# A change to a kernel

A Trainium2 kernel in raw Bass. Each change is traced through the code before it is run; then its result is given, and at the end why.

## The inputs

The reference program's inputs, by name, type and shape:

~~~text
x: float32 [5000, 128]
src: int32 [85000]
dst: int32 [85000]
L0_gnn_W: float32 [128, 128]
L0_gnn_b: float32 [128]
L1_gnn_W_edge: float32 [128, 256]
L1_gnn_W_node: float32 [128, 128]
L1_gnn_b_node: float32 [128]
L2_gnn_W1: float32 [128, 128]
L2_gnn_a_src1: float32 [16, 8]
L2_gnn_a_dst1: float32 [16, 8]
L2_gnn_b1: float32 [128]
L2_gnn_W2: float32 [128, 128]
L2_gnn_a_src2: float32 [16, 8]
L2_gnn_a_dst2: float32 [16, 8]
L2_gnn_b2: float32 [128]
L3_gnn_Wq: float32 [128, 128]
L3_gnn_bq: float32 [128]
L3_gnn_Wk: float32 [128, 128]
L3_gnn_bk: float32 [128]
L3_gnn_Wv: float32 [128, 128]
L3_gnn_bv: float32 [128]
L3_gnn_Wskip: float32 [128, 128]
L3_gnn_bskip: float32 [128]
~~~

## The kernel

This version passes the check below. Parts that the changes do not touch are left out, as marked.

~~~python
from contextlib import ExitStack
import concourse.bass as bass
from concourse import mybir
F32 = mybir.dt.float32
BF16 = mybir.dt.bfloat16
I32 = mybir.dt.int32
ALU = mybir.AluOpType
ACT = mybir.ActivationFunctionType
AX = mybir.AxisListType
P = 128
G = 8
RING = 4
# ... lines 13 to 18 left out
class Count:
    def __init__(self, sem, per=1, by=1):
        self.sem, self.per, self.by, self.base = sem, per, by, 0
    def __call__(self, r, k=None):
        return self.sem, (r * self.per + (self.per if k is None else k + 1)) * self.by + self.base
    def close(self, rounds):
        self.base += rounds * self.per * self.by
class Place:
# ... lines 27 to 29 left out
    def plus(self, d):
        at = self.k + d
        return Place(self.i + at // RING, at % RING, self.g + d, self.n)
    def has(self, d):
        return not isinstance(self.g, int) or 0 <= self.g + d < self.n
def sweep(eng, n, turn, early=0, late=0):
    head = -(-late // RING) if late else 1
    last = (n - early) // RING
    for p in range(-early, head * RING):
        turn(Place(p // RING, p % RING, p, n))
    with eng.Fori(head, last) as i:
        for k in range(RING):
            turn(Place(i, k, i * RING + k, n))
    for p in range(last * RING, n + late):
        turn(Place(p // RING, p % RING, p, n))
def program(nc, x, src, dst, w0, b0, w_edge, w_node, b_node, w1, as1, ad1, b1, w2, as2, ad2, b2,
            wq, bq, wk, bk, wv, bv, wskip, bskip, out):
    N, D = x.shape
    E = src.shape[0]
    T = -(-E // P)
    NB = -(-N // P)
    NP = NB * P
    STEPS = T + NB - 1
# ... lines 53 to 59 stand in the diff
    Q_SCALE = float(D // HEADS3) ** -0.5
    DH = D + HEADS1
    assert D == P and NB % G == 0 and REST and NG * G == STEPS and NG % RING == 0
    first_drams = {h: nc.dram_tensor(f"first_dram{h}", [SP_ * h, P], F32, kind="Internal").ap()
# ... lines 64 to 69 stand in the diff
    ctx = ExitStack()
    with ctx:
        def sb(name, shape, dt=F32):
            return ctx.enter_context(nc.sbuf_tensor(name, shape, dt))
# ... lines 74 to 80 stand in the diff
        nodeS = sb("nodeS", [P, NB, HEADS1])
        deg = sb("deg", [P, NB, 1])
        srcT = sb("srcT", [P, SP_], I32)
        slotT = sb("slotT", [P, SP_], BF16)
        lastT = sb("lastT", [P, SP_], BF16)
        fresh = sb("fresh", [P, SP_ // G])
        ahead = sb("ahead", [P, SP_ // G, G], BF16)
# ... lines 88 to 97 stand in the diff
        wbuf = sb("wbuf", [P, 3, 4 * D])
        bias = sb("bias", [P, 8, D])
        srcI = sb("srcI", [P, RING, G], I32)
        O = sb("O", [P, 2, G, P])
        Ob = sb("Ob", [P, RING, G, P], BF16)
        Ot = sb("Ot", [P, RING, G, P], BF16)
        V = sb("V", [P, 2, G, DH])
# ... lines 105 to 123 left out
        psT = ctx.enter_context(nc.psum_tensor("psT", [P, G, P], BF16))
        psD = ctx.enter_context(nc.psum_tensor("psD", [P, G, P], F32))
        psS = ctx.enter_context(nc.psum_tensor("psS", [P, 512], F32))
        psA = ctx.enter_context(nc.psum_tensor("psA", [P, G, 256], F32))
        def top(ap):
            return ap.bitcast(BF16)[..., 1::2]
        def wide(ap, n):
            return ap.unsqueeze(len(ap.shape)).to_broadcast([*ap.shape, n])
        def heads(ap, h):
            return ap.rearrange("p g (h c) -> p g h c", h=h)
        def at_block(t, b, w):
            return t[:, bass.ds(b, 1), 0:w].rearrange("p o w -> p (o w)")
        def at_part(t, b, part):
            return t[:, bass.ds(b, 1), part, :].rearrange("p o w -> p (o w)")
        apart_sem = sem("apart")
        def apart(eng):
            eng.sem_inc(apart_sem, 1)
        reg_sets = {}
        def loaded(eng, which, table, g, n, most, of=None):
            if (eng.engine, which) not in reg_sets:
                reg_sets[eng.engine, which] = [eng.alloc_register(f"{which}_{j}") for j in range(n)]
# ... lines 145 to 160 stand in the diff
            inverse, normed, flip2, lhs2, made2, kept, part0, rest1, part1, part2, selfsum, selfmax, seeded, lowered, \
            powered, made3, skipped = (
                Count(sem(name)) for name in (
# ... lines 164 to 167 left out
        stored = [Count(sem(f"stored{r}"), 1, 16) for r in range(SLOTS)]
        out_sem = sem("out_stored")
        load_sem, c_sem = sem("load"), sem("const")
# ... lines 171 to 174 left out
        row = [work[0:1, k * 1024:(k + 1) * 1024] for k in range(2, 5)]
        flatA = psA[:, :, :].rearrange("p g w -> p (g w)")
# ... lines 177 to 181 left out
        iota_i = sb("iota_i", [P, P], I32)
# ... lines 183 to 196 left out
        with nc.Block() as block:
# ... lines 198 to 219 left out
            def _(eng):
# ... lines 221 to 226 left out
                eng.memset(ident[:, :], 0.0).then_inc(c_sem, 1)
                eng.memset(hmask[:, :], 1.0).then_inc(c_sem, 1)
                for k, value in enumerate((0.0, 1.0, -BIG)):
                    eng.memset(consts[:, k, :], value).then_inc(c_sem, 1)
                eng.wait_ge(c_sem, 8)
                eng.affine_select(out=ident[:, :], in_=ident[:, :], compare_op=ALU.not_equal, fill=1.0,
                                  base=0, pattern=[[-1, P]], channel_multiplier=1).then_inc(c_sem, 1)
                eng.affine_select(out=hmask[:, :], in_=hmask[:, :], compare_op=ALU.is_ge, fill=0.0,
                                  base=0, pattern=[[-(D // HEADS1), HEADS1]], channel_multiplier=1).then_inc(c_sem, 1)
                eng.wait_ge(c_sem, 10)
                eng.affine_select(out=hmask[:, :], in_=hmask[:, :], compare_op=ALU.is_ge, fill=0.0,
                                  base=D // HEADS1 - 1, pattern=[[D // HEADS1, HEADS1]],
                                  channel_multiplier=-1).then_inc(c_sem, 1)
                eng.iota(iota_i[:, :], pattern=[[1, P]], base=0, channel_multiplier=0).then_inc(c_sem, 1)
                eng.iota(sidx_i[:, :], pattern=[[P, SC]], base=0, channel_multiplier=1).then_inc(c_sem, 1)
                eng.iota(rowi[1][:, 0:T], pattern=[[1, T]], base=0, channel_multiplier=0).then_inc(c_sem, 1)
# ... lines 243 to 249 stand in the diff
                eng.memset(lastmax[:, :, :, :], 0.0).then_inc(c_sem, 1)
                eng.memset(lastmax1[:, :, :, :], 0.0).then_inc(c_sem, 1)
                eng.tensor_copy(sidx[:, 0, :], sidx_i[:, :]).then_inc(c_sem, 1)
                eng.tensor_copy(row[2][:, 0:T], rowi[1][:, 0:T]).then_inc(c_sem, 1)
                eng.memset(ones_row[:, :], 1.0).then_inc(c_sem, 1)
                eng.wait_ge(load_sem, 16 * 28)
                for k in range(4):
                    eng.tensor_scalar(adiag[:, k, :], hmask[:, :], acol[:, k:k + 1], None, ALU.mult).then_inc(c_sem, 1)
# ... lines 258 to 267 left out
        with nc.Block() as block:
            @block.vector
            def _(eng):
                count = 0
                def do(op, *a, **k):
                    nonlocal count
                    if count:
                        eng.wait_ge(prepared, count)
                    op(*a, **k).then_inc(prepared, 1)
                    count += 1
# ... lines 278 to 293 left out
                do(eng.tensor_copy, acc[:, 0:2, 0:D], psN[:, 4:6, :])
                marks["w1 w2"] = count
                for k, slot in enumerate((W1R, W2R)):
                    do(eng.tensor_copy, WG[k][:, 0:D], wraw[:, slot, :])
# ... lines 298 to 304 stand in the diff
                eng.wait_ge(fetched, 16 * 2 * SC)
                do(eng.tensor_copy, src_f, rows[1].bitcast(I32))
                marks["src"] = count
                do(eng.tensor_copy, dst_f, rows[0].bitcast(I32))
# ... lines 309 to 314 left out
                do(eng.tensor_scalar, first_r[:, :, 1:P], last_r[:, :, 0:P - 1], -BIG, None, ALU.mult)
                marks["first"] = count
                eng.wait_ge(tables_turned, SRC)
                do(eng.tensor_copy, srcT[:, :], psN[:, 0:SC, :].rearrange("p c s -> p (c s)"))
                marks["src out"] = count
# ... lines 320 to 332 stand in the diff
                marks["fresh row"] = count
                eng.wait_ge(tables_turned, SLOTS_)
                do(eng.tensor_copy, slotT[:, :], psN[:, 0:SC, :].rearrange("p c s -> p (c s)"))
# ... lines 336 to 360 left out
            def _(eng):
                eng.wait_ge(prepared, marks["steps"])
                for c in range(SC):
                    for n, of in enumerate((e_rows, s_rows)):
                        eng.indirect_dma_start(
                            out=rows[n][:, c, :].bitcast(I32), out_offset=None, in_=of,
                            in_offset=bass.IndirectOffsetOnAxis(ap=tb_i[:, 0, c:c + 1], axis=0),
                        ).then_inc(fetched, 16)
            @block.tensor
            def _(eng):
                def spread_row(of, n):
                    for a in range(0, n, 512):
                        z = min(n, a + 512)
                        ins = eng.matmul(vall[0][:, a:z], ones_row[0:1, :], of[:, a:z], start=True, stop=True)
                    ins.then_inc(spread, 1)
                def turn(of):
                    for c in range(SC):
                        ins = eng.transpose(psN[:, c, :], of[:, c, :], ident[:, :])
                    ins.then_inc(tables_turned, 1)
                eng.wait_ge(prepared, marks["tile row"])
                spread_row(row[0], T)
                for k, slot in enumerate((W0, WEA, WEB, WN, W1R, W2R)):
                    ins = eng.transpose(psN[:, k, :], wraw[:, slot, :], ident[:, :])
                ins.then_inc(weights_turned, 1)
                eng.wait_ge(prepared, marks["w1 w2"])
                for k in range(2):
                    ins = eng.matmul(psS[:, 64 * k:64 * k + 2 * HEADS1], acc[:, k, 0:D],
# ... lines 388 to 429 left out
        def flip_y(eng, n, c):
            for g in range(H):
                ins = eng.transpose(n.turned[:, g, :], n.Y[:, g, :], ident[:, :])
            ins.then_inc(c.sem, 1)
        def product(eng, n, w, c):
            for g in range(H):
                ins = eng.matmul(n.ps[:, g, 0:w.shape[1]], n.YT[:, g, :], w, start=True, stop=True)
# ... lines 437 to 487 left out
        def close(counts, rounds):
            for c in counts:
                c.close(rounds)
# ... lines 491 to 493 left out
                def _(eng):
                    for unit in units(6):
                        if n := unit(0):
                            norm_total(eng, n)
                        if n := unit(1):
                            row_slot_free(eng, n)
                            norm_centre(eng, n)
                        if n := unit(3):
                            norm_spread(eng, n)
                        if n := unit(5):
                            norm_scale(eng, n)
                @block.scalar
                def _(eng):
                    for unit in units(6):
                        if n := unit(0):
                            eng.copy(n.at(acc), const(0, DH)).then_inc(cleared.sem, 1)
                        if n := unit(2):
                            norm_square(eng, n)
                        if n := unit(4):
                            norm_root(eng, n)
                @block.sync
                def _(eng):
                    for u in range(UNITS):
                        n = Unit(u)
                        store_rows(eng, n, table, n.Y, normed)
# ... lines 519 to 587 left out
                def _(eng):
                    for u in range(UNITS):
                        n = Unit(u)
                        store_rows(eng, n, table, n.R, kept)
# ... lines 592 to 640 left out
                def _(eng):
                    for unit in units(7):
                        if n := unit(0):
                            copy_turned(eng, n, flip, lhs)
                        if n := unit(2):
                            norm_square(eng, n)
                        if n := unit(3):
                            norm_root(eng, n)
                        if n := unit(5):
                            copy_turned(eng, n, flip2, lhs2)
                        if n := unit(6):
                            gat_rows(eng, n)
# ... lines 653 to 669 left out
                def _(eng):
                    for u in range(UNITS):
                        n = Unit(u)
                        store_rows(eng, n, table, n.R, kept)
# ... lines 674 to 711 left out
        def self_and_sums(eng, n):
            c = D // HEADS1
            of = n.at(acc)[:, :, 0:DH].rearrange("p g (h c) -> p g h c", h=HEADS1)
# ... lines 715 to 745 left out
                def _(eng):
                    self_shares_exp(eng)
                    for unit in units(5):
                        if n := unit(1):
                            eng.wait_ge(*lowered(n.u))
                            eng.activation(n.Y2, n.Y2, ACT.Exp).then_inc(powered.sem, 1)
                        if n := unit(3):
                            copy_turned(eng, n, flip2, lhs2)
                        if n := unit(4):
                            gat_rows(eng, n)
                @block.tensor
                def _(eng):
                    for unit in units(5):
                        if n := unit(3):
                            slot_free(eng, n, kept)
                            eng.wait_ge(*normed(n.u))
                            flip_y(eng, n, flip2)
                        if n := unit(4):
                            eng.wait_ge(*lhs2(n.u))
                            product(eng, n, WG[1], made2)
                @block.sync
                def _(eng):
                    for u in range(UNITS):
                        n = Unit(u)
                        store_rows(eng, n, table, n.R, kept)
# ... lines 771 to 838 left out
                def _(eng):
                    for u in range(UNITS):
                        n = Unit(u)
                        store_rows(eng, n, table, n.R, kept)
# ... lines 843 to 849 left out
                def _(eng):
                    for u in range(UNITS):
                        n = Unit(u)
                        slot_free(eng, n, xnew)
                        weighted_mean(eng, n, HEADS3, ALU.max, SOFTMAX_EPS)
                        eng.wait_ge(*mean(n.u))
                        eng.tensor_tensor(n.at(X), n.at(X), n.Y, ALU.add).then_inc(xnew.sem, 1)
                @block.sync
                def _(eng):
                    eng.wait_ge(*xnew(UNITS - 1))
                    eng.dma_start(out[0:FULL * P, :].rearrange("(b p) f -> p b f", p=P), X[:, 0:FULL, :]).then_inc(out_sem, 16)
                    eng.dma_start(out[FULL * P:N, :], X[0:REST, FULL, :]).then_inc(out_sem, 16)
                    eng.wait_ge(out_sem, 32)
            close((own, denom, mean, xnew), UNITS)
        def fetch_groups(eng, n, table, release):
            tables_stored(eng)
            def turn(p):
                eng.wait_ge(*release(p.g - RING))
                eng.wait_ge(*index(p.g))
                apart(eng)
                for j in range(G):
                    eng.indirect_dma_start(
                        out=GT[:, p.k, j, 0:table.shape[1]], out_offset=None, in_=table,
                        in_offset=bass.IndirectOffsetOnAxis(ap=srcI[:, p.k, j:j + 1], axis=0),
                    ).then_inc(ring_rows[p.k].sem, 16)
            sweep(eng, n, turn)
        def copy_index(eng, p):
# ... lines 877 to 888 stand in the diff
                           skip_group_check=True)
        def add_group(eng, p, w):
            b = loaded(eng, "block", blk, p.g, 1, NB - 1, G)
# ... lines 892 to 953 stand in the diff
                            eng.wait_ge(*prodded(a.g))
                            eng.wait_ge(*sums(a.g - 2))
                            eng.activation(V[:, a.q, :, 0:D], prod[:, :, :], ACT.Relu).then_inc(values.sem, 1)
                    sweep(eng, NG, turn, early=RING)
                @block.vector
# ... lines 959 to 972 stand in the diff
                            eng.tensor_tensor(prod[:, :, :], psD[:, :, :], GT[:, a.k, :, 0:D], ALU.add).then_inc(prodded.sem, 1)
                    sweep(eng, NG, turn, early=1, late=1)
                @block.tensor
                def _(eng):
# ... lines 977 to 993 stand in the diff
                            eng.wait_ge(*values(p.g))
                            eng.wait_ge(*onehot32(p.g))
                            eng.wait_ge(*added(p.g - 1))
                            place = loaded(eng, "places", blk_rel, p.g, G, G - 1)
                            zero_places(eng, D)
                            for j in range(G):
                                to = psA[:, bass.ds(place[j], 1), 0:D].rearrange("p o w -> p (o w)")
                                ins = eng.matmul(to, O[:, p.q, j, :], V[:, p.q, j, 0:D], start=False, stop=j == G - 1,
# ... lines 1002 to 1030 stand in the diff
                eng.wait_ge(*nmax(p.g - 2))
                eng.copy(lastmax2[:, p.q, :, h:h + 1], lastT[:, bass.ds(p.g * G, G)].unsqueeze(2)).then_inc(flagged.sem, 1)
                eng.wait_ge(*newMed(p.g - 2))
                eng.copy(by_step(reset[:, p.q, 0, 0:HG]), ahead[:, bass.ds(p.g, 1), :].to_broadcast([P, h, G]))
                eng.copy(by_step(reset[:, p.q, 1, 0:HG]), back[:, bass.ds(p.g, 1), :].to_broadcast([P, h, G]))\
                   .then_inc(resets.sem, 1)
            def act_note(eng, p):
# ... lines 1038 to 1040 left out
                for j in range(G):
                    if j:
                        eng.wait_ge(*noted(p.g, j - 1))
                    else:
                        eng.wait_ge(*noted(p.g - 1))
                    apart(eng)
                    eng.copy(at_block(nodeM, b[j], h), by_step(newM[:, p.q, 0:HG])[:, :, j]).then_inc(noted.sem, 1)
            def act_rescale(eng, p):
                eng.wait_ge(*drop(p.g))
                eng.wait_ge(*scaled(p.g - 2))
                eng.activation(resc[:, p.q, 0:h], diff[:, p.q, 0:h], ACT.Exp).then_inc(rescale.sem, 1)
            def act_weight(eng, p):
                eng.wait_ge(*bound(p.g))
# ... lines 1054 to 1074 stand in the diff
                eng.wait_ge(*lastmaxed(p.g - 1))
                eng.transpose(logT, lg[:, p.q, 0:HG], ident[:, :]).then_inc(logitT.sem, 1)
            def pe_segT(eng, p):
                eng.wait_ge(*segmax(p.g))
                if HG < P:
# ... lines 1080 to 1086 stand in the diff
                for j in range(G):
                    for n, part in enumerate((top(lastmax[:, p.q, j, 0:h + 1]), top(lastmax1[:, p.q, j, 0:h + 1]),
                                              lastmax2[:, p.q, j, 0:h + 1])):
                        ins = eng.matmul(maxima[:, j, :], Ob[:, p.k, j, :], part, start=n == 0, stop=n == 2)
                ins.then_inc(nmax.sem, 1)
            def pe_maxedge(eng, p):
                eng.wait_ge(*newM2ed(p.g))
                for j in range(G):
                    new = top(newM[:, p.q, 0:HG]).rearrange("p (h g) -> p h g", g=G)[:, :, j]
                    for n, part in enumerate((new, top(newM1[:, p.q, j, 0:h]), newM2[:, p.q, j, 0:h])):
# ... lines 1097 to 1120 stand in the diff
                if gat:
                    eng.tensor_tensor(by_head(lg2[:, 0:HG]), dst_logits, GT[:, p.k, :, D:D + h], ALU.add)\
                       .then_inc(prodded.sem, 1)
                else:
                    eng.tensor_tensor(prod[:, :, :], psD[:, :, :], GT[:, p.k, :, 0:D], ALU.mult).then_inc(prodded.sem, 1)
            def dve_logit(eng, p):
                eng.wait_ge(*prodded(p.g))
                eng.wait_ge(*belowed(p.g - 2))
                if gat:
                    eng.scalar_tensor_tensor(out=lg[:, p.q, 0:HG], in0=lg2[:, 0:HG], scalar=0.2, in1=lg2[:, 0:HG],
                                             op0=ALU.mult, op1=ALU.max).then_inc(logit.sem, 1)
                else:
                    eng.tensor_reduce(lg[:, p.q, 0:HG], prod[:, :, :].rearrange("p g (h c) -> p (g h) c", h=h), AX.X,
                                      ALU.add).then_inc(logit.sem, 1)
# ... lines 1135 to 1140 left out
            def dve_lastmax(eng, p):
# ... lines 1142 to 1144 left out
                of, rest = lastmax[:, p.q, :, 0:h], lastmax1[:, p.q, :, 0:h]
# ... lines 1146 to 1184 left out
            def dve_below(eng, p):
                eng.wait_ge(*maxedge(p.g))
                eng.wait_ge(*weight(p.g - 2))
                eng.tensor_tensor(by_head(below[:, p.q, 0:HG]), by_head(lg[:, p.q, 0:HG]), edge_max, ALU.subtract)\
                   .then_inc(belowed.sem, 1)
                eng.wait_ge(*belowed(p.g))
                eng.tensor_scalar(below[:, p.q, 0:HG], below[:, p.q, 0:HG], 0.0, None, ALU.min).then_inc(bound.sem, 1)
            def dve_values(eng, p):
                eng.wait_ge(*weight(p.g))
                v = V[:, p.q, :, 0:VW].rearrange("p g (h c) -> p g h c", h=h)
# ... lines 1195 to 1211 stand in the diff
                    fetch_groups(eng, NG, table, values)
# ... lines 1213 to 1219 stand in the diff
                @block.scalar
                def _(eng):
                    def turn(p):
                        if p.has(RING):
# ... lines 1224 to 1231 stand in the diff
                            act_weight(eng, p)
                            if gat:
                                act_note(eng, p)
                            act_onehot32(eng, p)
                    sweep(eng, NG, turn, early=RING)
                @block.tensor
                def _(eng):
                    def turn(p):
                        if p.has(0):
# ... lines 1241 to 1248 stand in the diff
                            pe_maxedge(eng, p)
                        if p.has(1):
                            pe_segT(eng, p.plus(1))
                        if not gat and p.has(2):
# ... lines 1253 to 1255 left out
                    sweep(eng, NG, turn, early=2, late=1)
                @block.vector
                def _(eng):
                    tables_stored(eng)
# ... lines 1260 to 1267 stand in the diff
                            if p.has(1):
                                dve_prod(eng, p.plus(1))
                            if p.has(0):
# ... lines 1271 to 1289 left out
                        if p.has(0):
                            dve_below(eng, p)
                        if p.has(1):
                            dve_lastmax(eng, p.plus(1))
# ... lines 1294 to 1302 stand in the diff
        T0, T1, T2, T3, T4 = tables
        norm_phase(T0)
        with nc.Block() as block:
            @block.vector
            def _(eng):
                eng.wait_ge(first_stored, 16 * (HEADS1 + HEADS3))
                eng.memset(GT[:, :, :, D:D + 1], 1.0)
# ... lines 1310 to 1338 left out
~~~

## The check

Each version is built for the chip and then run in the instruction-level simulator with its race detector on. The run must end, and the outputs must be finite and agree with the reference within bounds. A version can fail by a data race, a semaphore race, a deadlock, NaN or inf, wrong values, a read of memory that it has not written, or a refusal by the build. The simulator fills memory that was never written with NaN and refuses most reads of bytes that still belong to an earlier tile.

## Change 1, to the kernel above

~~~diff
--- before.py
+++ after.py
@@ -53,7 +53,6 @@
     NG = -(-STEPS // G)
     SC = -(-(NG * G) // P)
     SP_ = SC * P
-    PLACES, STRIDE = 9, 170
     FULL, REST = N // P, N % P
     UNITS = NB // H
     HEADS1, HEADS3 = as1.shape[0], 2
@@ -64,6 +63,7 @@
                    for h in (HEADS1, HEADS3)}
     dst_pad = nc.dram_tensor("dst_pad", [(T + 1) * P], I32, kind="Internal").ap()
     src_pad = nc.dram_tensor("src_pad", [(T + 1) * P], I32, kind="Internal").ap()
+    hot_drams = [nc.dram_tensor(name, [NG * P, G * P], BF16, kind="Internal").ap() for name in ("onehots", "onehots_turned")]
     block_dram = nc.dram_tensor("block_dram", [SP_], I32, kind="Internal").ap()
     tables = [nc.dram_tensor(f"table{i}", [NP, w], F32, kind="Internal").ap()
               for i, w in enumerate((D, D, D + HEADS1, D + HEADS1, 2 * D))]
@@ -74,7 +74,7 @@
         def sem(name):
             return ctx.enter_context(nc.semaphore(name))
         X = sb("X", [P, NB, D])
-        acc = sb("acc", [P, NB + PLACES, DH])
+        acc = sb("acc", [P, NB + G, DH])
         nodeQ = sb("nodeQ", [P, NB, 3, D], BF16)
         nodeD = sb("nodeD", [P, NB, 3, HEADS1], BF16)
         nodeM = sb("nodeM", [P, NB, HEADS1])
@@ -88,10 +88,10 @@
         back = sb("back", [P, SP_ // G, G], BF16)
         blk = sb("blk", [1, SP_], I32)
         blk_rel = sb("blk_rel", [1, SP_], I32)
-        blk_off = sb("blk_off", [1, SP_], I32)
         ident = sb("ident", [P, P])
         identb = sb("identb", [P, P], BF16)
-        iotab = sb("iotab", [P, P], BF16)
+        iota = sb("iota", [P, P])
+        stageD = sb("stageD", [P, 2, G, 3 * HEADS1], BF16)
         zerob = sb("zerob", [1, 512], BF16)
         GT = sb("GT", [P, RING, G, 2 * D])
         consts = sb("consts", [P, 3, 1])
@@ -145,16 +145,19 @@
             regs = reg_sets[eng.engine, which]
             eng.load(regs, table[0:1, bass.ds(g * (of or n), n)])
             return [eng.snap(r, min_val=0, max_val=most) for r in regs]
-        index, onehot, onehot32, turned, onehotT, toedge, prodded, logit, logitT, segmax, segT, flagged, lastmaxed, \
+        index, staged, onehot, onehot32, turned, onehotT, toedge, prodded, logit, logitT, segmax, segT, flagged, lastmaxed, \
             lastmax1ed, lastmax2ed, nmax, pens, tmaxed, resets, carried, forward, newMed, newM1ed, newM2ed, drop, rescale, noted, \
             maxedge, belowed, bound, weight, values, sums, scaled, added = credited = [
                 Count(sem(name)) for name in (
-                    "index", "onehot", "onehot32", "turned", "onehotT", "toedge", "prodded", "logit", "logitT", "segmax",
+                    "index", "staged", "onehot", "onehot32", "turned", "onehotT", "toedge", "prodded", "logit", "logitT", "segmax",
                     "segT", "flagged", "lastmaxed", "lastmax1ed", "lastmax2ed", "nmax", "pens", "tmaxed", "resets", "carried",
                     "forward", "newMed", "newM1ed", "newM2ed", "drop", "rescale", "noted", "maxedge", "belowed", "bound",
                     "weight", "values", "sums", "scaled", "added")]
-        noted.per = G
+        noted.per = added.per = G
         ring_rows = [Count(sem(f"rows{r}"), 1, 16 * G) for r in range(RING)]
+        ring_hot = [Count(sem(f"hot{r}"), 1, 16) for r in range(RING)]
+        ring_hotT = [Count(sem(f"hotT{r}"), 1, 16) for r in range(RING)]
+        iota_laid = sem("iota_laid")
         ring_first = [Count(sem(f"first{r}"), 1, 16) for r in range(RING)]
         whole, whole_exp = Count(sem("whole"), 9), Count(sem("whole_exp"), 2)
         degrees, own, denom, mean, cleared, flip, lhs, made, biased, xnew, total, centred, squared, variance, spread_, root, \
@@ -243,7 +246,7 @@
             @block.vector
             def _(eng):
                 eng.wait_ge(c_sem, 14)
-                eng.tensor_copy(iotab[:, :], iota_i[:, :]).then_inc(c_sem, 1)
+                eng.tensor_copy(iota[:, :], iota_i[:, :]).then_inc(c_sem, 1)
                 eng.tensor_copy(identb[:, :], ident[:, :]).then_inc(c_sem, 1)
                 eng.memset(zerob[:, :], 0.0).then_inc(c_sem, 1)
                 eng.memset(newM[:, :, :], -BIG).then_inc(c_sem, 1)
@@ -298,7 +301,7 @@
                 for k, slot in enumerate((WKR, WVR, WQR, WSR)):
                     do(eng.tensor_copy, WX[:, k * D:(k + 1) * D], wraw[:, slot, :])
                 do(eng.tensor_scalar, bias[:, 6, :], bias[:, 6, :], Q_SCALE, None, ALU.mult)
-                do(eng.memset, acc[:, NB:NB + PLACES, :], 0.0)
+                do(eng.memset, acc[:, NB:NB + G, :], 0.0)
                 eng.wait_ge(weights_turned, 2)
                 for k in range(2):
                     do(eng.tensor_copy, WG[k][:, D:D + 2 * HEADS1], psS[:, 64 * k:64 * k + 2 * HEADS1])
@@ -320,13 +323,6 @@
                 eng.wait_ge(block_loaded, 16)
                 blk_g, rel_g = (t[:, :].rearrange("p (g j) -> p g j", j=G) for t in (blk, blk_rel))
                 do(eng.tensor_tensor, rel_g, blk_g, blk_g[:, :, 0:1].to_broadcast([1, SP_ // G, G]), ALU.subtract)
-                do(eng.tensor_copy, row[0][:, 0:SP_], blk_rel[:, :])
-                do(eng.tensor_scalar, row[1][:, 0:SP_], row[0][:, 0:SP_], 3.0, 2.0, ALU.is_ge, ALU.mult)
-                do(eng.scalar_tensor_tensor, out=row[1][:, 0:SP_], in0=row[0][:, 0:SP_], scalar=float(STRIDE),
-                   in1=row[1][:, 0:SP_], op0=ALU.mult, op1=ALU.add)
-                do(eng.tensor_scalar, row[0][:, 0:SP_], row[0][:, 0:SP_], 6.0, 2.0, ALU.is_ge, ALU.mult)
-                do(eng.tensor_tensor, row[1][:, 0:SP_], row[1][:, 0:SP_], row[0][:, 0:SP_], ALU.add)
-                do(eng.tensor_copy, blk_off[:, :], row[1][:, 0:SP_])
                 do(eng.tensor_copy, row[0][:, 0:SP_], blk[:, :])
                 do(eng.memset, row[1][:, 0:1], 1.0)
                 do(eng.tensor_tensor, row[1][:, 1:SP_], row[0][:, 1:SP_], row[0][:, 0:SP_ - 1], ALU.not_equal)
@@ -877,12 +873,21 @@
             if not (isinstance(p.i, int) and p.i <= 0):
                 eng.wait_ge(*ring_rows[p.k](p.i - 1))
             eng.copy(srcI[:, p.k, :], srcT[:, bass.ds(p.g * G, G)]).then_inc(index.sem, 1)
-        def one_hot(eng, out_, p):
-            return eng.tensor_tensor(out_, iotab[:, :].unsqueeze(1).to_broadcast([P, G, P]),
-                                     wide(slotT[:, bass.ds(p.g * G, G)], P), ALU.is_equal)
+        def load_hots(eng, p, rows_free, turned_free):
+            for c in rows_free:
+                eng.wait_ge(*c(p.g - RING))
+                apart(eng)
+            eng.dma_start(Ob[:, p.k, :, :], hot_drams[0][bass.ds(p.g * P, P), :].rearrange("p (g e) -> p g e", g=G))\
+               .then_inc(ring_hot[p.k].sem, 16)
+            for c in turned_free:
+                eng.wait_ge(*c(p.g - RING))
+                apart(eng)
+            eng.dma_start(Ot[:, p.k, :, :], hot_drams[1][bass.ds(p.g * P, P), :].rearrange("p (g e) -> p g e", g=G))\
+               .then_inc(ring_hotT[p.k].sem, 16)
         def rows_closed(n):
             for k in range(RING):
-                ring_rows[k].close(len(range(k, n, RING)))
+                for c in (ring_rows, ring_hot, ring_hotT):
+                    c[k].close(len(range(k, n, RING)))
         def zero_places(eng, w):
             for a in range(0, G, 2):
                 eng.matmul(psA[:, a:a + 2, 0:w], zerob[0:1, 0:P], zerob[0:1, 0:2 * w], start=True, stop=False,
@@ -892,62 +897,100 @@
             a = acc[:, bass.ds(b[0], G), 0:w]
             eng.wait_ge(*sums(p.g))
             eng.wait_ge(*added(p.g - 1))
-            eng.tensor_tensor(a, a, psA[:, :, 0:w], ALU.add).then_inc(added.sem, 1)
+            eng.tensor_tensor(a, a, psA[:, :, 0:w], ALU.add).then_inc(added.sem, G)
         def sum_pass(table):
             w = D + 1
             with nc.Block() as block:
                 @block.gpsimd
                 def _(eng):
                     fetch_groups(eng, NG, table, sums)
+                @block.sync
+                def _(eng):
+                    def turn(p):
+                        eng.wait_ge(*onehot(p.g))
+                        apart(eng)
+                        eng.dma_start(hot_drams[0][bass.ds(p.g * P, P), :].rearrange("p (g e) -> p g e", g=G), Ob[:, p.k, :, :])\
+                           .then_inc(ring_hot[p.k].sem, 16)
+                        eng.wait_ge(*onehotT(p.g))
+                        apart(eng)
+                        eng.dma_start(hot_drams[1][bass.ds(p.g * P, P), :].rearrange("p (g e) -> p g e", g=G), Ot[:, p.k, :, :])\
+                           .then_inc(ring_hotT[p.k].sem, 16)
+                    sweep(eng, NG, turn)
+                    for k in range(RING):
+                        eng.wait_ge(*ring_hot[k](NG // RING - 1))
+                        eng.wait_ge(*ring_hotT[k](NG // RING - 1))
                 @block.scalar
                 def _(eng):
                     def turn(p):
                         if p.has(RING):
                             copy_index(eng, p.plus(RING))
+                        if p.has(1):
+                            a = p.plus(1)
+                            eng.wait_ge(*onehot(a.g))
+                            eng.wait_ge(*sums(a.g - 2))
+                            eng.copy(O[:, a.q, :, :], Ob[:, a.k, :, :]).then_inc(onehot32.sem, 1)
+                            eng.wait_ge(*turned(a.g))
+                            if not (isinstance(a.i, int) and a.i <= 0):
+                                eng.wait_ge(*ring_hotT[a.k](a.i - 1))
+                            eng.copy(Ot[:, a.k, :, :], psT[:, :, :]).then_inc(onehotT.sem, 1)
                     sweep(eng, NG, turn, early=RING)
                 @block.vector
                 def _(eng):
                     tables_stored(eng)
+                    eng.tensor_copy(psS[:, 0:P], iota[:, :]).then_inc(iota_laid, 1)
+                    eng.wait_ge(iota_laid, 1)
+                    def turn(p):
+                        if p.has(2):
+                            a = p.plus(2)
+                            eng.wait_ge(*turned(a.g - RING))
+                            eng.wait_ge(*onehot32(a.g - RING))
+                            if not (isinstance(a.i, int) and a.i <= 0):
+                                eng.wait_ge(*ring_hot[a.k](a.i - 1))
+                            eng.tensor_tensor(Ob[:, a.k, :, :], psS[:, 0:P].unsqueeze(1).to_broadcast([P, G, P]),
+                                              wide(slotT[:, bass.ds(a.g * G, G)], P), ALU.is_equal).then_inc(onehot.sem, 1)
+                        if p.has(-1):
+                            add_group(eng, p.plus(-1), w)
+                    sweep(eng, NG, turn, early=2, late=1)
+                @block.tensor
+                def _(eng):
                     def turn(p):
                         if p.has(1):
                             a = p.plus(1)
-                            eng.wait_ge(*sums(a.g - 2))
-                            one_hot(eng, O[:, a.q, :, :], a).then_inc(onehot32.sem, 1)
-                        if p.has(-1):
-                            add_group(eng, p.plus(-1), w)
-                    sweep(eng, NG, turn, early=1, late=1)
-                @block.tensor
-                def _(eng):
-                    def turn(p):
-                        eng.wait_ge(*ring_rows[p.k](p.i))
-                        eng.wait_ge(*onehot32(p.g))
-                        eng.wait_ge(*added(p.g - 1))
-                        place = loaded(eng, "places", blk_rel, p.g, G, G - 1)
-                        zero_places(eng, w)
-                        for j in range(G):
-                            to = psA[:, bass.ds(place[j], 1), 0:w].rearrange("p o w -> p (o w)")
-                            ins = eng.matmul(to, O[:, p.q, j, :], GT[:, p.k, j, 0:w], start=False, stop=j == G - 1,
-                                             skip_group_check=True)
-                        ins.then_inc(sums.sem, 1)
-                    sweep(eng, NG, turn)
-            close((index, onehot32, sums, added), NG)
+                            eng.wait_ge(*onehot(a.g))
+                            eng.wait_ge(*onehotT(a.g - 1))
+                            for j in range(G):
+                                ins = eng.transpose(psT[:, j, :], Ob[:, a.k, j, :], identb[:, :])
+                            ins.then_inc(turned.sem, 1)
+                        if p.has(0):
+                            eng.wait_ge(*ring_rows[p.k](p.i))
+                            eng.wait_ge(*onehot32(p.g))
+                            eng.wait_ge(*added(p.g - 1))
+                            place = loaded(eng, "places", blk_rel, p.g, G, G - 1)
+                            zero_places(eng, w)
+                            for j in range(G):
+                                to = psA[:, bass.ds(place[j], 1), 0:w].rearrange("p o w -> p (o w)")
+                                ins = eng.matmul(to, O[:, p.q, j, :], GT[:, p.k, j, 0:w], start=False, stop=j == G - 1,
+                                                 skip_group_check=True)
+                            ins.then_inc(sums.sem, 1)
+                    sweep(eng, NG, turn, early=1)
+            close((index, onehot, turned, onehotT, onehot32, sums, added), NG)
             rows_closed(NG)
         def mlp_pass(table):
             with nc.Block() as block:
                 @block.gpsimd
                 def _(eng):
                     fetch_groups(eng, NG, table, prodded)
+                @block.sync
+                def _(eng):
+                    sweep(eng, NG, lambda p: load_hots(eng, p, (onehot32,), (toedge,)))
                 @block.scalar
                 def _(eng):
                     def turn(p):
                         if p.has(1):
                             a = p.plus(1)
-                            eng.wait_ge(*onehot(a.g))
+                            eng.wait_ge(*ring_hot[a.k](a.i))
                             eng.wait_ge(*sums(a.g - 2))
-                            eng.copy(O[:, a.q, :, :], Ob[:, a.q, :, :]).then_inc(onehot32.sem, 1)
-                            eng.wait_ge(*turned(a.g))
-                            eng.wait_ge(*toedge(a.g - 2))
-                            eng.copy(Ot[:, a.q, :, :], psT[:, :, :]).then_inc(onehotT.sem, 1)
+                            eng.copy(O[:, a.q, :, :], Ob[:, a.k, :, :]).then_inc(onehot32.sem, 1)
                         if p.has(RING):
                             copy_index(eng, p.plus(RING))
                         if p.has(1):
@@ -959,14 +1002,10 @@
                 def _(eng):
                     tables_stored(eng)
                     def turn(p):
-                        if p.has(1):
-                            a = p.plus(1)
-                            eng.wait_ge(*turned(a.g - 2))
-                            eng.wait_ge(*onehot32(a.g - 2))
-                            one_hot(eng, Ob[:, a.q, :, :], a).then_inc(onehot.sem, 1)
                         if p.has(-1):
                             add_group(eng, p.plus(-1), D)
                         if p.has(1):
+                            a = p.plus(1)
                             eng.wait_ge(*ring_rows[a.k](a.i))
                             eng.wait_ge(*toedge(a.g))
                             eng.wait_ge(*values(a.g - 1))
@@ -977,17 +1016,12 @@
                     def turn(p):
                         if p.has(1):
                             a = p.plus(1)
-                            eng.wait_ge(*onehot(a.g))
-                            eng.wait_ge(*onehotT(a.g - 1))
-                            for j in range(G):
-                                ins = eng.transpose(psT[:, j, :], Ob[:, a.q, j, :], identb[:, :])
-                            ins.then_inc(turned.sem, 1)
                             b = loaded(eng, "blocks", blk, a.g, G, NB - 1)
-                            eng.wait_ge(*onehotT(a.g))
+                            eng.wait_ge(*ring_hotT[a.k](a.i))
                             eng.wait_ge(*prodded(a.g - 1))
                             for j in range(G):
                                 for part in range(3):
-                                    ins = eng.matmul(psD[:, j, :], Ot[:, a.q, j, :], at_part(nodeQ, b[j], part),
+                                    ins = eng.matmul(psD[:, j, :], Ot[:, a.k, j, :], at_part(nodeQ, b[j], part),
                                                      start=part == 0, stop=part == 2)
                             ins.then_inc(toedge.sem, 1)
                         if p.has(0):
@@ -1002,29 +1036,31 @@
                                                  skip_group_check=True)
                             ins.then_inc(sums.sem, 1)
                     sweep(eng, NG, turn, early=1)
-            close((index, onehot, onehot32, turned, onehotT, toedge, prodded, values, sums, added), NG)
+            close((index, onehot32, toedge, prodded, values, sums, added), NG)
             rows_closed(NG)
         def softmax_pass(kind, table, h):
             gat = kind == "gat"
             HG, C = h * G, D // h
             VW = D + h
             f0 = 0 if gat else D
-            logT, segR = flatA[0:HG, 1536:1536 + P], flatA[:, 1536 + P:1536 + P + HG]
+            flatT = psT[:, :, :].rearrange("p g e -> p (g e)").bitcast(F32)
+            logT, segR = flatT[0:HG, 0:P], flatT[:, P:P + HG]
             maxima = psS[:, 0:G * (h + 1)].rearrange("p (g w) -> p g w", g=G)
             edge_max = psS[:, 256:256 + HG].rearrange("p (g h) -> p g h", g=G)
-            psP = flatA[:, 0:1536].rearrange("p (n w) -> p n w", n=3)[:, :, 0:3 * STRIDE]\
-                .rearrange("p n (k w) -> p n k w", k=3)[:, :, :, 0:VW]
             dst_logits = psD[:, :, :].rearrange("p g e -> p (g e)")[:, 0:HG].rearrange("p (g h) -> p g h", g=G)
             def by_head(ap):
                 return ap.rearrange("p (g h) -> p g h", g=G)
             def by_step(ap):
                 return ap.rearrange("p (h g) -> p h g", g=G)
-            def act_turned(eng, p):
-                eng.wait_ge(*turned(p.g))
-                eng.wait_ge(*maxedge(p.g - RING))
-                eng.copy(Ot[:, p.k, :, :], psT[:, :, :]).then_inc(onehotT.sem, 1)
+            def act_stage(eng, p):
+                b = loaded(eng, "staged", blk, p.g, G, NB - 1)
+                eng.wait_ge(*toedge(p.g - 2))
+                apart(eng)
+                for j in range(G):
+                    ins = eng.copy(stageD[:, p.q, j, :], nodeD[:, bass.ds(b[j], 1), :, :].rearrange("p o k w -> p (o k w)"))
+                ins.then_inc(staged.sem, 1)
             def act_onehot32(eng, p):
-                eng.wait_ge(*onehot(p.g))
+                eng.wait_ge(*ring_hot[p.k](p.i))
                 eng.wait_ge(*sums(p.g - 2))
                 eng.copy(O[:, p.q, :, :], Ob[:, p.k, :, :]).then_inc(onehot32.sem, 1)
             def act_flags(eng, p):
@@ -1054,21 +1090,20 @@
                 eng.wait_ge(*sums(p.g - 2))
                 v = V[:, p.q, :, 0:VW].rearrange("p g (h c) -> p g h c", h=h)
                 eng.activation(v[:, :, :, C:C + 1], by_head(below[:, p.q, 0:HG]).unsqueeze(3), ACT.Exp).then_inc(weight.sem, 1)
-            def pe_turn(eng, p):
-                eng.wait_ge(*onehot(p.g))
-                eng.wait_ge(*onehotT(p.g - 1))
-                for j in range(G):
-                    ins = eng.transpose(psT[:, j, :], Ob[:, p.k, j, :], identb[:, :])
-                ins.then_inc(turned.sem, 1)
             def pe_toedge(eng, p):
-                b = loaded(eng, "blocks", blk, p.g, G, NB - 1)
-                eng.wait_ge(*onehotT(p.g))
+                if gat:
+                    eng.wait_ge(*staged(p.g))
+                else:
+                    b = loaded(eng, "blocks", blk, p.g, G, NB - 1)
+                eng.wait_ge(*ring_hotT[p.k](p.i))
                 eng.wait_ge(*prodded(p.g - 1))
                 for j in range(G):
-                    to = dst_logits[:, j, :] if gat else psD[:, j, :]
                     for part in range(3):
-                        ins = eng.matmul(to, Ot[:, p.k, j, :], at_part(nodeD if gat else nodeQ, b[j], part),
-                                         start=part == 0, stop=part == 2)
+                        if gat:
+                            to, of = dst_logits[:, j, :], stageD[:, p.q, j, part * h:(part + 1) * h]
+                        else:
+                            to, of = psD[:, j, :], at_part(nodeQ, b[j], part)
+                        ins = eng.matmul(to, Ot[:, p.k, j, :], of, start=part == 0, stop=part == 2)
                 ins.then_inc(toedge.sem, 1)
             def pe_logitT(eng, p):
                 eng.wait_ge(*logit(p.g))
@@ -1080,7 +1115,7 @@
                     apart(eng)
                 eng.transpose(segR, seg[0:HG, p.q, :], ident[0:HG, 0:HG]).then_inc(segT.sem, 1)
             def pe_maxima(eng, p):
-                eng.wait_ge(*onehot(p.g))
+                eng.wait_ge(*ring_hot[p.k](p.i))
                 eng.wait_ge(*flagged(p.g))
                 eng.wait_ge(*lastmax2ed(p.g))
                 eng.wait_ge(*belowed(p.g - 1))
@@ -1097,24 +1132,13 @@
                         ins = eng.matmul(edge_max[:, j, :], Ot[:, p.k, j, :], part, start=n == 0, stop=n == 2)
                 ins.then_inc(maxedge.sem, 1)
             def pe_sums(eng, p):
-                off = loaded(eng, "places", blk_off, p.g, G, STRIDE * 7 + 4)
-                eng.wait_ge(*added(p.g - 1))
-                apart(eng)
-                for n in range(3):
-                    eng.matmul(flatA[:, 512 * n:512 * n + 3 * STRIDE], zerob[0:1, 0:P], zerob[0:1, 0:3 * STRIDE],
-                               start=True, stop=False, skip_group_check=True)
                 eng.wait_ge(*values(p.g))
                 eng.wait_ge(*onehot32(p.g))
-                apart(eng)
                 for j in range(G):
-                    ins = eng.matmul(flatA[:, bass.ds(off[j], VW)], O[:, p.q, j, :], V[:, p.q, j, 0:VW], start=False,
-                                     stop=j == G - 1, skip_group_check=True)
+                    if j % 2 == 0:
+                        eng.wait_ge(*added(p.g - 1, j + 1))
+                    ins = eng.matmul(psA[:, j, 0:VW], O[:, p.q, j, :], V[:, p.q, j, 0:VW], start=True, stop=True)
                 ins.then_inc(sums.sem, 1)
-            def dve_onehot(eng, p):
-                eng.wait_ge(*nmax(p.g - RING))
-                eng.wait_ge(*turned(p.g - RING))
-                eng.wait_ge(*onehot32(p.g - RING))
-                one_hot(eng, Ob[:, p.k, :, :], p).then_inc(onehot.sem, 1)
             def dve_prod(eng, p):
                 eng.wait_ge(*ring_rows[p.k](p.i))
                 eng.wait_ge(*toedge(p.g))
@@ -1195,17 +1219,20 @@
                 eng.tensor_tensor(v[:, :, :, 0:C], heads(GT[:, p.k, :, f0:f0 + D], h),
                                   v[:, :, :, C:C + 1].to_broadcast([P, G, h, C]), ALU.mult).then_inc(values.sem, 1)
             def dve_scale(eng, p):
-                b = loaded(eng, "block", blk, p.g, 1, NB - 1, G)
+                b = loaded(eng, "blocks", blk, p.g, G, NB - 1)
                 a = at_block(acc, b[0], VW).rearrange("p (h c) -> p h c", h=h)
                 eng.wait_ge(*rescale(p.g))
                 eng.wait_ge(*added(p.g - 1))
                 eng.tensor_tensor(a, a, wide(resc[:, p.q, 0:h], C + 1), ALU.mult).then_inc(scaled.sem, 1)
-                return b[0]
+                return b
             def dve_add(eng, p, b):
-                a = acc[:, bass.ds(b, PLACES), 0:VW].rearrange("p (n k) w -> p n k w", n=3)
                 eng.wait_ge(*sums(p.g))
                 eng.wait_ge(*scaled(p.g))
-                eng.tensor_tensor(a, a, psP, ALU.add).then_inc(added.sem, 1)
+                for j in range(G):
+                    a = at_block(acc, b[j], VW)
+                    if j:
+                        eng.wait_ge(*added(p.g, j - 1))
+                    eng.tensor_tensor(a, a, psA[:, j, 0:VW], ALU.add).then_inc(added.sem, 1)
             with nc.Block() as block:
                 @block.gpsimd
                 def _(eng):
@@ -1213,7 +1240,9 @@
                 @block.sync
                 def _(eng):
                     def turn(p):
+                        load_hots(eng, p, (nmax, onehot32), (toedge, maxedge))
                         eng.wait_ge(*segmax(p.g - RING))
+                        apart(eng)
                         eng.dma_start(first[0:HG, p.k, :], first_drams[h][bass.ds(p.g * HG, HG), :])\
                            .then_inc(ring_first[p.k].sem, 16)
                     sweep(eng, NG, turn)
@@ -1224,8 +1253,8 @@
                             copy_index(eng, p.plus(RING))
                         if p.has(0):
                             act_rescale(eng, p)
-                        if p.has(2):
-                            act_turned(eng, p.plus(2))
+                        if gat and p.has(2):
+                            act_stage(eng, p.plus(2))
                         if p.has(1):
                             act_flags(eng, p.plus(1))
                         if p.has(0):
@@ -1241,8 +1270,6 @@
                             pe_maxima(eng, p)
                         if gat and p.has(1):
                             pe_toedge(eng, p.plus(1))
-                        if p.has(2):
-                            pe_turn(eng, p.plus(2))
                         if p.has(1):
                             pe_logitT(eng, p.plus(1))
                         if p.has(0):
@@ -1260,8 +1287,6 @@
                     eng.memset(lastmax[:, :, :, h:h + 1], 0.0)
                     eng.memset(lastmax1[:, :, :, h:h + 1], 0.0)
                     def turn(p):
-                        if p.has(2):
-                            dve_onehot(eng, p.plus(2))
                         if gat:
                             if p.has(0):
                                 dve_pen(eng, p)
@@ -1294,9 +1319,9 @@
                         if p.has(0):
                             dve_values(eng, p)
                     sweep(eng, NG, turn, early=2, late=2)
-            close((index, onehot, onehot32, turned, onehotT, toedge, prodded, logit, logitT, segmax, segT, flagged, lastmaxed,
+            close((index, onehot32, toedge, prodded, logit, logitT, segmax, segT, flagged, lastmaxed,
                    lastmax1ed, lastmax2ed, nmax, pens, tmaxed, resets, carried, forward, newMed, newM1ed, newM2ed, drop, rescale,
-                   maxedge, belowed, bound, weight, values, sums, scaled, added, *([noted] if gat else [])), NG)
+                   maxedge, belowed, bound, weight, values, sums, scaled, added, *([staged, noted] if gat else [])), NG)
             rows_closed(NG)
             for k in range(RING):
                 ring_first[k].close(len(range(k, NG, RING)))
~~~

### Trace

1. The hunks in order.
- Constants: PLACES and STRIDE go. New DRAM pair `hot_drams` [NG*P, G*P] BF16. `acc` becomes NB + G blocks.
- SBUF: `blk_off` and `iotab` go; `iota` F32 and `stageD` [P, 2, G, 3*HEADS1] BF16 come.
- Semaphores: `staged`, four `hot`, four `hotT`, `iota_laid`; `added.per = G`.
- Setup: fills `iota`, clears the G spare blocks of `acc`, drops the `blk_off` arithmetic.
- `load_hots` replaces `one_hot`; `rows_closed` closes three rings; `add_group` increments `added` by G.
- `sum_pass` builds Ob and Ot, stores both to DRAM, and uses psS and psT.
- `mlp_pass` loads them by DMA.
- `softmax_pass`: `logT` and `segR` move to psT; `act_stage` feeds `pe_toedge`; sums go to eight places in psA; `dve_add` makes eight adds; closes change.

2. Space. `iota` adds 256 B per partition over `iotab`. `stageD` is 2·8·3·HEADS1·2 = 96·HEADS1 B. `blk_off` frees 4·SP_ B and `acc` loses one place. SBUF use does not grow. In PSUM, psT is 2 KiB (one bank), psD 4 KiB (two), psS one, psA 8 KiB (four): eight banks, unchanged.

3. Who writes `iota` before psS takes it? `eng.tensor_copy(iota[:, :], iota_i[:, :])` in setup, in an earlier block. Then `sum_pass` copies it to `psS[:, 0:P]` as F32, a 4-byte write as the Trainium skill's PSUM page wants of VectorE, with `wait_ge(iota_laid, 1)` before the reads. The compare has one tensor input in PSUM and one in SBUF, so the limit of one PSUM input holds. Slot numbers below 128 are exact in BF16. Nothing else printed in the pass touches psS.

4. Ob in `sum_pass`. Vector runs early=2: at p=-2, plus(2) gives at=4, so i=0, k=0, g=0, and the ring_hot wait is skipped. At p=2, a.g=4, a.i=1, k=0: it waits for turned(0), onehot32(0) and `ring_hot[0](0)`, value 16 plus base. Those are all three readers of the slot: PE transpose, ACT copy, DMA store. In the loop a.i is symbolic and at least 1, so the wait is never below the first store. Is the ring count ambiguous between two stores? The round i+1 store waits for onehot of a group whose writer waited for store i, so only one is in flight. This meets the skill's DMA rule that only the full 16 means landed.

5. Ot and psT in `sum_pass`. PE waits `onehotT(a.g - 1)` before rewriting psT; ACT waits `turned(a.g)` and `ring_hotT[a.k](a.i - 1)` before rewriting Ot; sync waits onehotT before storing. Can these cycle? PE at turn p needs onehot(p+1), which Vector issues at turn p-1 before add(p-2), and onehotT(p), which ACT issues at turn p-1 after sums(p-2). Each dependency points to an earlier turn, and Vector's add(p-1) follows sums(p). No cycle. At the end sync waits for `(NG // RING - 1)` on all eight rings; NG is a multiple of 4, so every store has landed before the block closes.

6. `load_hots`. For g=4, mlp waits onehot32(0) then toedge(0); in that pass ACT alone reads Ob and PE toedge alone reads Ot. Softmax waits nmax and onehot32 for Ob, toedge and maxedge for Ot: exactly `pe_maxima`, `act_onehot32`, `pe_toedge`, `pe_maxedge`. Those consumers waited on the previous load, so loads on one ring semaphore do not overlap. For g<4 the credited base serves; the credit lines are left out, but `added.per` is set beside `noted.per`, and segmax already waits RING back. Could sync hold PE up for ever? toedge(g) falls in PE turn g-1 or g-2, while load g needs maxedge(g-4) and onehot32(g-4), from turn g-4. No cycle.

7. `act_stage`. On ACT turn p it stages g=p+2 after toedge(p), the last reader of that q slot. `toedge(p)` comes from PE turn p-1 and needs staged(p) from ACT turn p-2, so this advances. Columns: `nodeD` row flattened as (k w) gives part·HEADS1 + w, and PE reads `part * h:(part + 1) * h` with h = HEADS1 in gat. Widths agree. Only the last of eight copies increments; ACT is strict FIFO by the skill's PSUM page, and `act_flags` relies on the same shape with its two reset copies.

8. `logT`/`segR` in psT. F32 view has 512 columns; use is 0..P and P..P+HG, at most 256, in one bank as before. `pe_logitT` waits `lastmaxed(p.g-1)` and `pe_segT` waits segmax, so the DVE reader of the other half has ended before PE writes. The removed `pe_turn` leaves psT with no other user in the pass.

9. psA sums. Place j is 1 KiB, two per bank; VW = D + h fits 256. At j=0 of group g the wait is (g-1)·8 + 2 + base: places 0 and 1 of g-1 have been added. At j=6 it is (g-1)·8 + 8. So PE enters a bank only after both its reads, while DVE reads a later bank. The skill says `first_mm` clears bits, not data, so start=True at odd j leaves place j-1 intact.

10. `dve_add`. Add j waits g·8 + j + base, the increment of add j-1, so repeated blocks accumulate in order. `dve_scale` waits for all eight of g-1 and add 0 waits scaled(g). Result per block equals the earlier per-place sum, since each step goes to its own `b[j]`. Between `dve_scale` and `dve_add` the values in `b` must survive; `loaded` returns them through `eng.snap`, so they do not depend on the register set "blocks" staying unchanged; the call lines are left out.

11. Bases. `add_group` adds 8 with per=8, and close moves 8·NG in every pass. onehot, turned, onehotT are incremented and closed only in `sum_pass`; staged and noted only in gat. The rings advance once per group in all passes and `rows_closed` covers them. `acc[b0 : b0+8]` ends at most at NB+6, inside NB + G.

12. The riskiest new access is PE writing psA while DVE still adds the earlier group; `added(p.g - 1, j + 1)` closes it per bank. DRAM reuse is closed by the ring waits at the end of `sum_pass`. No fault was found; the remaining doubt lies in left-out lines. The forecast is a pass.

Verdict before the run: it passes the check (chance of passing: 79 in 100).

### Result

The version passed the check. It also gave the right result on a Trainium2 chip.

## Why change 1 passed

A near version failed with a data race:

~~~text
RaceCondition: Single-core race (core 0)
WRITE(Ob) without proper synchronization with prior op READ(Ob) that updates hot0 to 352, but this WRITE only waited on hot0 >= 336. The prior op is SDMA packets on HWDGE queue of SP (qSPDynamicHW) engines 0,1,2,3,4,5,6,7,8,9,10,11,12,13,14,15 (#237 on engine 0).
Prior Instruction I-1092 :  SP DMACopy out=[dt.bfloat16@onehots_set:R[SP_tmp_1090][[1024, 128], [1, 1024]], R64[SP_bcreg1_lo:SP_bcreg1_hi]] in=[dt.bfloat16@Ob_set:[[4096, 128], [1, 1024]], R64[SP_bcreg1_lo:SP_bcreg1_hi]] queue=qSPDynamicHW mode=Copy oob_is_err=True cce_op=AluOpType.bypass single_packet=False ant_dge_precooked=True  update:S[hot0]+=16
[cut]
~~~

From that version to this one:

~~~diff
--- before.py
+++ after.py
@@ -885,7 +885,4 @@
             eng.dma_start(Ot[:, p.k, :, :], hot_drams[1][bass.ds(p.g * P, P), :].rearrange("p (g e) -> p g e", g=G))\
                .then_inc(ring_hotT[p.k].sem, 16)
-        def hots_stored(eng):
-            for c in (*ring_hot, *ring_hotT):
-                eng.wait_ge(c.sem, c.base)
         def rows_closed(n):
             for k in range(RING):
@@ -920,4 +917,7 @@
                            .then_inc(ring_hotT[p.k].sem, 16)
                     sweep(eng, NG, turn)
+                    for k in range(RING):
+                        eng.wait_ge(*ring_hot[k](NG // RING - 1))
+                        eng.wait_ge(*ring_hotT[k](NG // RING - 1))
                 @block.scalar
                 def _(eng):
@@ -983,5 +983,4 @@
                 @block.sync
                 def _(eng):
-                    hots_stored(eng)
                     sweep(eng, NG, lambda p: load_hots(eng, p, (onehot32,), (toedge,)))
                 @block.scalar
@@ -1241,5 +1240,4 @@
                 @block.sync
                 def _(eng):
-                    hots_stored(eng)
                     def turn(p):
                         load_hots(eng, p, (nmax, onehot32), (toedge, maxedge))
~~~

The change adds a reader of `Ob` that outlives the compute: the SP store `eng.dma_start(hot_drams[0][...], Ob[:, p.k, :, :])`. Its last trip has no later in-pass writer to wait for it.

The closing loop `eng.wait_ge(*ring_hot[k](NG // RING - 1))`, with its `ring_hotT` twin, holds SP inside `sum_pass` until every store has landed. What follows the block is then ordered after those reads.

The near version waited only in `hots_stored`, on SP alone, when a later pass began. Its message names the store that raises hot0 to 352, which is 22 × 16 and the last on ring 0, and a write of `Ob` that had waited only for 336, which is 21 × 16. Vector's last in-pass wait, `ring_hot[a.k](a.i - 1)` at a.i = 21, is also 336. No in-pass write of slot 0 follows store 22.

The writer's id is cut. SP's own loads were behind `c.base`, so the write is likely another engine reusing `Ob` between the passes, in left-out lines.

The deciding rule comes from message and code: a block's end does not by itself wait for SP's DMAs in flight. The Trainium skill's DMA page agrees that only the full count on the completion semaphore means the data has landed.

The trace in hindsight. The forecast was right. Step 5 decided it: "every store has landed before the block closes". With 88 groups that wait is 22 × 16 = 352 on each of eight semaphores, the value the near version's write lacked.

Step 12 used the loop only for "DRAM reuse". The near run shows that the reuse of `Ob` was at stake too, and it ranked psA as riskiest.

Step 5 holds a false clause that did not affect the forecast: "Vector's add(p-1) follows sums(p)" is backwards. `add_group` waits for the sums of its own group, so add(p-1) follows sums(p-1), and PE waits for `added(p.g - 1)` before it makes sums(p). Vector makes that add in its turn p, so "Each dependency points to an earlier turn" is too strong as well, though there is still no cycle. Step 6 rested on left-out credit lines for the first four groups, and step 10 on left-out call lines between `dve_scale` and `dve_add`. The pass settles both for the simulator, and the correct chip result is consistent with it.

To carry over. When a change makes an SP DMA read an SBUF buffer that later phases reuse, check that its last completion is waited for before the block ends, or that every engine that next writes the buffer is ordered after it, and not only the engine that issues the next DMA.
